# A change to a kernel

A Trainium2 kernel in raw Bass. Each change is traced through the code before it is run; then its result is given, and at the end why.

## The kernel

This version passes the check below. Parts that the changes do not touch are left out, as marked.

~~~python
from contextlib import ExitStack
import numpy as np
import concourse.bass as bass
from concourse import mybir
F32 = mybir.dt.float32
F32R = mybir.dt.float32r
BF16 = mybir.dt.bfloat16
I32 = mybir.dt.int32
U32 = mybir.dt.uint32
ALU = mybir.AluOpType
ACT = mybir.ActivationFunctionType
AX = mybir.AxisListType.X
P = 128
B, S, D = 8, 512, 256
T = B * S
NH, DH = 16, 16
WIN = 64
KD = D // P
NT = S // P
# ... lines 20 to 22 left out
KI, KS_ = I // P, IS // P
EPS = 1e-5
SCALE = DH ** -0.5
NEG = -1e30
HQ = 4
# ... lines 28 to 35 stand in the diff
def three(h_l, h_r, l_l, l_r):
    return ((h_l, h_r), (h_l, l_r), (l_l, h_r))
def wait_alone(eng, tally, sem, value):
    eng.wait_ge(sem, value)
    eng.sem_inc(tally[eng.engine], 1)
def build(nc, d):
    with ExitStack() as ctx:
        def sem(name):
            return ctx.enter_context(nc.semaphore(name))
        def scratch(name, shape):
            return nc.dram_tensor(name, shape, F32).ap()
        d["qk"] = scratch("qk_parts", (B, 4, D, S))
        d["vx"] = scratch("v_ext", (B, S, NH * VW))
        d["ot"] = scratch("attn_t", (B, UB, P, S))
        d["rden"] = scratch("rden", (B, NH, S))
        d["hn"] = scratch("h_rows", (T, D))
        d["ht"] = scratch("h_t", (B, P, 2, KD, S))
# ... lines 53 to 63 stand in the diff
    TT = T // P
    with ExitStack() as ctx:
        def sb(name, shape, dt=F32):
            return ctx.enter_context(nc.sbuf_tensor(name, shape, dt))
        group = sb("group", [P, TT, E, CT], BF16)
        wparts = sb("wparts", [P, TT, E, 3], BF16)
        pm = sb("pm", [P, TT, E], BF16)
        with ExitStack() as inner:
            def sbi(name, shape, dt=F32):
                return inner.enter_context(nc.sbuf_tensor(name, shape, dt))
# ... lines 74 to 85 left out
                    sp.dma_start(blk[:], d["blk"]).then_inc(c_in, 16)
                    sp.dma_start(before[:], d["before"]).then_inc(c_in, 16)
                    sp.wait_ge(c_in, 32)
            output(nc, d, sem, tally, ident, eps, x1, probs)
# ... lines 90 to 96 stand in the diff
        w32 = sb("wqkv", [P, 3, KD, D])
        w_hi = sb("wqkv_hi", [P, 3, KD, D], F32R)
        w_lo = sb("wqkv_lo", [P, 3, KD, D], F32R)
        bv = sb("bv", [P, D])
# ... lines 101 to 108 left out
        qk = sb("qk", [P, 2, 4, KD, S], F32R)
        vx = sb("vx", [P, 2, NT, NH * VW])
        ps_t = ctx.enter_context(nc.psum_tensor("ps_t", [P, KD, S], F32))
        ps_qk = ctx.enter_context(nc.psum_tensor("ps_qk", [P, 4, S], F32))
        ps_v = ctx.enter_context(nc.psum_tensor("ps_v", [P, 2, 2, D], F32))
# ... lines 114 to 116 left out
        ready = sem("p_ready")
# ... lines 118 to 132 left out
        with nc.Block() as block:
            @block.sync
            def _(sp):
                sp.dma_start(ident[:], d["ident"]).then_inc(w_in, 16)
                sp.dma_start(bias[:, 0], d["bq"]).then_inc(w_in, 16)
                sp.dma_start(bias[:, 1], d["bk"]).then_inc(w_in, 16)
                sp.dma_start(bv[:], d["bv"]).then_inc(w_in, 16)
                sp.dma_start(x[:, 0], d["x"][0]).then_inc(x_in[0], 16)
                for n, w in enumerate(("Wq", "Wk", "Wv")):
                    sp.dma_start(w32[:, n], d[w]).then_inc(w_in, 16)
                sp.dma_start(x[:, 1], d["x"][1]).then_inc(x_in[1], 16)
                def step(i, h, more):
                    b = i * 2 + h
                    if more:
# ... lines 147 to 150 left out
                    sp.dma_start(d["qk"][b].rearrange("c (m p) q -> p c m q", p=P),
                                 qk[:, h].bitcast(F32)).then_inc(out_s[h], 16)
                    sp.dma_start(d["vx"][b].rearrange("(t p) n -> p t n", p=P), vx[:, h]).then_inc(out_s[h], 16)
                with sp.Fori(0, B // 2 - 1) as i:
# ... lines 155 to 158 left out
                for h in range(2):
                    sp.wait_ge(out_s[h], 32 * (B // 2))
            @block.gpsimd
            def _(pool):
# ... lines 163 to 169 stand in the diff
                act.activation(w_hi[:], w32[:], ACT.Copy).then_inc(whi, 1)
                act.wait_ge(ready, 2)
                def std_of(b):
                    act.wait_ge(mv_s, b * NT + NT)
                    act.activation(std[:], mv[:, :, 1], ACT.Sqrt, bias=eps[:, 0:1]).then_inc(std_s, 1)
# ... lines 175 to 177 left out
                def qk_hi(b, h, first):
                    for n in range(4):
# ... lines 180 to 183 left out
                        act.activation(qk[:, h, 2 * w, m], ps_qk[:, n], ACT.Identity,
                                       bias=bias[:, w, m:m + 1]).then_inc(qhi_s, 1)
                std_of(0)
                hi_parts(0, 0, True)
                def step(b, h, first, more):
                    if more:
                        std_of(b + 1)
                    qk_hi(b, h, first)
                    if more:
# ... lines 193 to 195 left out
                with act.Fori(1, B // 2 - 1) as i:
# ... lines 197 to 201 left out
            def _(dve):
                dve.wait_ge(whi, 1)
                dve.tensor_tensor(w_lo[:], w32[:], w_hi[:].bitcast(F32), ALU.subtract).then_inc(wlo, 1)
                def norm(i, h, b, first):
# ... lines 206 to 208 left out
                    for t in range(NT):
                        wait_alone(dve, tally, stat_s, b * NT + (t + 1))
# ... lines 211 to 224 left out
                def qkv_parts(b, h, first):
                    for n in range(4):
                        w, m = n // 2, n % 2
                        dve.wait_ge(qhi_s, b * 4 + (n + 1))
                        dve.scalar_tensor_tensor(out=qk[:, h, 2 * w + 1, m], in0=ps_qk[:, n],
                                                 scalar=bias[:, w, m:m + 1], in1=qk[:, h, 2 * w, m].bitcast(F32),
                                                 op0=ALU.add, op1=ALU.subtract).then_inc(qlo_s, 1)
                    for n in range(2):
                        dve.wait_ge(v_s, b * 2 + (n + 1))
                        for k in range(2):
                            t = 2 * n + k
                            last = dve.tensor_tensor(
                                vx[:, h, t].rearrange("p (a c) -> p a c", c=VW)[:, :, 0:DH],
                                ps_v[:, n, k].rearrange("p (a c) -> p a c", c=DH),
                                bv[:].rearrange("p (a c) -> p a c", c=DH), ALU.add)
                        last.then_inc(vev_s, 1)
                dve.wait_ge(ready, 2)
# ... lines 242 to 250 left out
                with dve.Fori(0, B // 2 - 1) as i:
# ... lines 252 to 256 left out
            def _(pe):
                def transposes(b, h, first):
# ... lines 259 to 261 left out
                    for k in range(KD):
                        for t in range(NT):
                            last = pe.transpose(ps_t[:, k, t * P:(t + 1) * P], xn[:, h, t, k * P:(k + 1) * P], ident[:])
                    last.then_inc(tr_s, 1)
                def q_and_k(b, h, first):
                    pe.wait_ge(tlo_s, b + 1)
                    for n in range(4):
# ... lines 269 to 271 left out
                        ms = slice(m * P, (m + 1) * P)
# ... lines 273 to 278 left out
                def v(b, h, first):
                    for n in range(2):
                        if not first:
                            pe.wait_ge(vev_s, b * 2 + (n - 1))
                        for j in range(2):
                            t = 2 * n + j
                            ts = slice(t * P, (t + 1) * P)
# ... lines 286 to 294 left out
                def step(b, h, first, more):
                    q_and_k(b, h, first)
                    if more:
                        transposes(b + 1, 1 - h, False)
                    v(b, h, first)
                step(0, 0, True, True)
                step(1, 1, False, True)
                with pe.Fori(1, B // 2 - 1) as i:
                    step(i * 2, 0, False, True)
# ... lines 304 to 310 stand in the diff
        SL = UB
# ... lines 312 to 335 stand in the diff
        mtlo_s = sem("a_mtlo")
        st_s = sem("a_st")
        exp_s = sem("a_exp")
        av_s = sem("a_av")
# ... lines 340 to 396 stand in the diff
                        m_rows(*after(b, t, 1))
                    if load_next:
# ... lines 399 to 405 stand in the diff
                    for t in range(UB):
                        body(b, t, True)
                for t in range(UB):
                    body(B - 1, t, False)
                store(B - 1, UB - 1)
                for h in range(2):
                    sp.wait_ge(out_s[h], 16 * NU // 2)
            @block.vector
            def _(dve):
# ... lines 415 to 574 stand in the diff
            return ctx.enter_context(nc.sbuf_tensor(name, shape, dt))
        wo32 = sb("wo32", [P, KD, D])
        wo_hi = sb("wo_hi", [P, KD, D], F32R)
        wo_lo = sb("wo_lo", [P, KD, D], F32R)
# ... lines 579 to 582 left out
        ot = sb("ot", [P, 2, KD, S])
# ... lines 584 to 601 left out
        ps_w = ctx.enter_context(nc.psum_tensor("ps_w", [P, 2, 2, D], F32))
        ps_t = ctx.enter_context(nc.psum_tensor("ps_t3", [P, KD, S], F32))
        ps_g = ctx.enter_context(nc.psum_tensor("ps_g", [P, NT, E], F32))
# ... lines 605 to 631 left out
        with nc.Block() as block:
            @block.sync
            def _(sp):
                def load(b, h):
                    for k in range(KD):
                        for u in range(UB // KD):
                            src = d["ot"][b, k * (UB // KD) + u].rearrange("(h r) q -> h r q", r=32)[:, 0:DH]
                            sp.dma_start(ot[u * HQ * DH:(u + 1) * HQ * DH, h, k], src).then_inc(ot_in[h], 16)
                        sp.dma_start(rd[:, h, k], d["rden"][b, k * (NH // KD):(k + 1) * (NH // KD), :].unsqueeze(1)
                                     .to_broadcast([NH // KD, DH, S])).then_inc(ot_in[h], 16)
                    sp.dma_start(x[:, h], d["x"][b]).then_inc(x_in[h], 16)
                for b in range(B):
                    src = d["ot"][b].rearrange("t (h r) q -> t h r q", r=32)[:, :, DH, :]
                    sp.dma_start(den[b * NH:(b + 1) * NH], src).then_inc(den_in, 16)
                for dst, src in ((wo32, "Wo"), (ga32, "gate"), (bo, "bo")):
                    sp.dma_start(dst[:], d[src]).then_inc(w_in, 16)
# ... lines 648 to 652 left out
                def step(b, h, more):
                    if more:
# ... lines 655 to 661 left out
                with sp.Fori(0, B // 2 - 1) as i:
# ... lines 663 to 669 left out
            def _(pool):
# ... lines 671 to 683 left out
                with pool.Fori(1, B // 2) as i:
# ... lines 685 to 687 left out
            def _(act):
# ... lines 689 to 696 left out
                def std_of(b):
                    act.wait_ge(mv_s, b * NT + NT)
                    act.activation(std[:], mv[:, :, 1], ACT.Sqrt, bias=eps[:, 0:1]).then_inc(std_s, 1)
                def rest(b, h, first):
# ... lines 701 to 707 left out
                def step(i, b, h, first, more2, more1):
# ... lines 709 to 712 left out
                    rest(b, h, first)
                step(0, 0, 0, True, True, True)
                step(0, 1, 1, True, True, True)
                with act.Fori(1, B // 2 - 1) as i:
# ... lines 717 to 721 left out
                act.activation(gl[:], gl[:], ACT.Exp).then_inc(ge_s, 1)
            @block.vector
            def _(dve):
# ... lines 725 to 727 left out
                def divide(i, b, h, first):
# ... lines 729 to 731 left out
                    dve.tensor_tensor(on[:, h], ot[:, h], rd[:, h], ALU.mult).then_inc(on_s, 1)
                def residual_norm(b, h, first):
# ... lines 734 to 738 left out
                    for t in range(NT):
                        if t % 2 == 0:
                            wait_alone(dve, tally, x1_s, b * 2 + (t // 2 + 1))
                        dve.bn_stats(stats[:, t], x1[:, b * NT + t, :]).then_inc(stat_s, 1)
                    for t in range(NT):
                        wait_alone(dve, tally, stat_s, b * NT + (t + 1))
# ... lines 745 to 755 left out
                def rest(b, h):
# ... lines 757 to 766 left out
                def step(i, b, h, more2, more1, first=False):
# ... lines 768 to 771 left out
                    rest(b, h)
# ... lines 773 to 776 left out
                with dve.Fori(1, B // 2 - 1) as i:
# ... lines 778 to 785 left out
                dve.tensor_reduce(gmax[:], logits[:].rearrange(flat), AX, ALU.max).then_inc(soft_s, 1)
# ... lines 787 to 790 left out
                dve.tensor_reduce(gs[:], gl[:].rearrange(flat), AX, ALU.add).then_inc(soft_s, 1)
# ... lines 792 to 798 left out
            def _(pe):
                def wo(b, h, first):
                    pe.wait_ge(otlo_s, b + 1)
                    for n in range(2):
                        if not first:
                            pe.wait_ge(x1_s, b * 2 + (n - 1))
                        for j in range(2):
                            ts = slice((2 * n + j) * P, (2 * n + j + 1) * P)
# ... lines 807 to 812 left out
                def transposes(b, h, first):
# ... lines 814 to 816 left out
                    for k in range(KD):
                        for t in range(NT):
                            last = pe.transpose(ps_t[:, k, t * P:(t + 1) * P], hn[:, h, t, k * P:(k + 1) * P], ident[:])
                    last.then_inc(tr_s, 1)
                def gate(b, h, first):
# ... lines 822 to 824 left out
                    for t in range(NT):
                        ts = slice(t * P, (t + 1) * P)
# ... lines 827 to 848 left out
def shared(nc, d, sem, ident, x1, probs, pe_, cur, blk):
    with ExitStack() as ctx:
        def sb(name, shape, dt=F32):
            return ctx.enter_context(nc.sbuf_tensor(name, shape, dt))
# ... lines 853 to 866 left out
        ob = sb("ob", [P, 2, NT, D])
# ... lines 868 to 896 left out
        with nc.Block() as block:
            @block.sync
            def _(sp):
# ... lines 900 to 903 left out
                def step(b, h, more):
# ... lines 905 to 908 left out
                    sp.dma_start(d["out"].rearrange("(b t p) n -> b p t n", t=NT, p=P)[b], ob[:, h]).then_inc(out_s[h], 16)
# ... lines 910 to 944 left out
            def _(dve):
# ... lines 946 to 967 left out
                def step(b, h, first):
# ... lines 969 to 975 left out
                    for t in range(NT):
# ... lines 977 to 979 left out
                        dve.tensor_tensor(ob[:, h, t], ps_y[:, t % 2, 0:D], x1[:, b * NT + t, :], ALU.add).then_inc(yev_s, 1)
# ... lines 981 to 1027 left out
def rank(nc, d, sem, ident, probs, pe_, cur, blk, before, slot1, pm, jt, group, wparts):
    with ExitStack() as ctx:
        def sb(name, shape, dt=F32):
            return ctx.enter_context(nc.sbuf_tensor(name, shape, dt))
# ... lines 1032 to 1049 left out
        with nc.Block() as block:
# ... lines 1051 to 1055 left out
            def _(dve):
                def done(ins):
# ... lines 1058 to 1110 left out
def experts(nc, d, sem, tally, ident, pm, group, wparts):
# ... lines 1112 to 1114 left out
    with ExitStack() as ctx:
        def sb(name, shape, dt=F32):
            return ctx.enter_context(nc.sbuf_tensor(name, shape, dt))
# ... lines 1118 to 1148 left out
        const = sem("e_const")
# ... lines 1150 to 1171 left out
        def loop(eng, body, peel_first=True):
            body(0, 0, True, True)
            body(1, 1, False, True)
            with eng.Fori(1, E // 2 - 1) as i:
                body(i * 2, 0, False, True)
                body(i * 2 + 1, 1, False, True)
            body(E - 2, 0, False, True)
            body(E - 1, 1, False, False)
        def steps_of(w):
            return -(-(w + 1) * KD * I // STEP)
        with nc.Block() as block:
# ... lines 1183 to 1198 left out
            def _(pool):
                def gather(e, s):
                    if not (isinstance(e, int) and e == 0):
                        wait_alone(pool, tally, tr_s, e)
                    wait_alone(pool, tally, idx_s, e + 1)
# ... lines 1204 to 1207 left out
                def body(e, s, first, more):
                    for m in range(KI):
                        pool.wait_ge(hhi_s, e * KI + (m + 1))
                        pool.tensor_tensor(h_lo[:, m], h32[:, m % 2], h_hi[:, m].bitcast(F32), ALU.subtract).then_inc(hlo_s, 1)
                        if m == 4 and more:
                            gather(e + 1, 1 - s)
                    for c in range(CT):
                        wait_alone(pool, tally, ys_s, e * CT + (c + 1))
                        if c == 0 and not first:
                            wait_alone(pool, tally, sc_s, e * (16 * CT))
                        pool.indirect_dma_start(d["out"], bass.IndirectOffsetOnAxis(ap=idx[:, s, c:c + 1], axis=0),
                                                ys[:, s, c], None, compute_op=ALU.add).then_inc(sc_s, 16)
# ... lines 1220 to 1222 left out
            def _(act):
# ... lines 1224 to 1236 left out
                def body(e, s, first, more):
                    for m in range(KI):
                        act.wait_ge(gu_s, e * KI + (m + 1))
                        if not (first and m < 2):
                            act.wait_ge(h_s, e * KI + (m - 1))
                        act.activation(ge[:, m % 2], ps_gu[:, m % 2, 0], ACT.Gelu).then_inc(gelu_s, 1)
                        if more:
                            if m == 0 and not first:
                                act.wait_ge(y_s, e * CT)
                            w_part(e + 1, 1 - s, m)
                        act.wait_ge(h_s, e * KI + (m + 1))
                        if m == 0 and not first:
                            act.wait_ge(y_s, e * CT)
                        act.activation(h_hi[:, m], h32[:, m % 2], ACT.Copy).then_inc(hhi_s, 1)
                    for c in range(CT):
                        act.wait_ge(y_s, e * CT + (c + 1))
                        if c == 0:
                            act.wait_ge(wt_s, e + 1)
                            if not first and not (isinstance(e, int) and e == 1):
                                act.wait_ge(sc_s, e * (16 * CT) - 16 * CT)
                        act.activation(ys[:, s, c], ps_y[:, c % 2, 0:D], ACT.Copy, scale=wt[:, s, c:c + 1]).then_inc(ys_s, 1)
                        if c == 1 and more:
                            x_hi(e + 1)
                loop(act, body)
            @block.vector
            def _(dve):
                dve.wait_ge(c_in, 32)
                dve.tensor_copy(iota[:], iota32[:]).then_inc(const, 1)
                dve.tensor_copy(ids[:], ids32[:]).then_inc(const, 1)
                dve.wait_ge(const, 2)
# ... lines 1267 to 1307 left out
                def body(e, s, first, more):
                    for m in range(KI):
                        dve.wait_ge(gelu_s, e * KI + (m + 1))
                        if not (first and m < 2):
                            dve.wait_ge(hlo_s, e * KI + (m - 1))
                        dve.tensor_tensor(h32[:, m % 2], ge[:, m % 2], ps_gu[:, m % 2, 1], ALU.mult).then_inc(h_s, 1)
                        if more:
                            if m == 0:
                                if first:
                                    pass
                                list_rhs(e + 1)
                                one_hot(e + 1, 0, False)
                            elif m < HC:
                                one_hot(e + 1, m, False)
                            if m == 4:
                                list_out(e + 1, 1 - s, first)
                            w_part(e + 1, 1 - s, m)
                    if more:
                        x_lo(e + 1)
                loop(dve, body)
            @block.tensor
            def _(pe):
# ... lines 1330 to 1344 left out
                pe.wait_ge(const, 2)
# ... lines 1346 to 1348 left out
                def body(e, s, first, more):
                    pe.wait_ge(wlo_s, e * KI + KI)
                    pe.wait_ge(xlo_s, e + 1)
                    for m in range(KI):
                        if not (first and m < 2):
                            pe.wait_ge(h_s, e * KI + (m - 1))
                        for n in range(2):
                            c = 0
                            for k in range(KD):
                                for l, r in three(up(w_hi, s, n, k, m), xt_hi[:, k], up(w_lo, s, n, k, m), xt_lo[:, k]):
                                    last = pe.matmul(ps_gu[:, m % 2, n], l, r, start=c == 0, stop=c == 3 * KD - 1)
                                    c += 1
                        last.then_inc(gu_s, 1)
                        if m == 4 and more:
                            list_product(e + 1, False)
                    for t in range(CT):
                        if not (first and t < 2):
                            pe.wait_ge(ys_s, e * CT + (t - 1))
                        ts = slice(t * P, (t + 1) * P)
                        c = 0
                        for k in range(KI):
                            if t == 0:
                                pe.wait_ge(hlo_s, e * KI + (k + 1))
                            for l, r in three(h_hi[:, k, ts], down(w_hi, s, k), h_lo[:, k, ts], down(w_lo, s, k)):
                                last = pe.matmul(ps_y[:, t % 2, 0:D], l, r, start=c == 0, stop=c == 3 * KI - 1)
                                c += 1
                        last.then_inc(y_s, 1)
                        if t == 1 and more:
                            pe.wait_ge(lst_s, e + 2)
                            transposes(e + 1)
                loop(pe, body)
_OUT = ((B, S, D), "float32")
def _mask():
# ... lines 1382 to 1384 left out
    first = np.where(near | (p == 0) | (c == 0), 0.0, NEG)
    c = np.arange(2 * P)[None]
    rest = np.where((c >= p) & (c <= p + 2 * WIN), 0.0, NEG)
    return np.concatenate([first, rest], 1).astype(np.float32)
def _layouts(a):
    def rows(w):
# ... lines 1391 to 1431 left out
~~~

## The check

Each version is built for the chip and then run in the instruction-level simulator with its race detector on. The run must end, and the outputs must be finite and agree with the reference within bounds. A version can fail by a data race, a semaphore race, a deadlock, NaN or inf, wrong values, a read of memory that it has not written, or a refusal by the build. The simulator fills memory that was never written with NaN and refuses most reads of bytes that still belong to an earlier tile.

## Change 1, to the kernel above

~~~diff
--- before.py
+++ after.py
@@ -28,8 +28,8 @@
 UB = NH // HQ
 NU = B * UB
 VW = 32
-ROWS = 50
-M_ROW = 48
+TERMS = 3 * DH
+M_ROW = 96
 LO = [0] + [P * i - WIN for i in range(1, NT)]
 HI = [S] + [min(P * i + P + WIN, S) for i in range(1, NT)]
 W = [h - l for l, h in zip(LO, HI)]
@@ -53,11 +53,13 @@
         ident = ctx.enter_context(nc.sbuf_tensor("ident", [P, P], F32))
         bias = ctx.enter_context(nc.sbuf_tensor("bias_qk", [P, 2, KD], F32))
         eps = ctx.enter_context(nc.sbuf_tensor("eps", [P, 1], F32))
-        tally = {nc.vector.engine: sem("tally_dve"), nc.gpsimd.engine: sem("tally_pool")}
+        tally = {nc.vector.engine: sem("tally_dve"), nc.gpsimd.engine: sem("tally_pool"),
+                 nc.sync.engine: sem("tally_sp")}
         att = ctx.enter_context(ExitStack())
-        ks = att.enter_context(nc.sbuf_tensor("ks", [ROWS, UB, HQ, S], F32R))
-        project(nc, d, sem, tally, ident, bias, eps, ks)
-        attend(nc, d, sem, tally, ident, ks)
+        ks = att.enter_context(nc.sbuf_tensor("ks", [P, UB, HQ, S], F32R))
+        qs = att.enter_context(nc.sbuf_tensor("qs", [P, UB, HQ, S], F32R))
+        project(nc, d, sem, tally, ident, bias, eps, ks, qs)
+        attend(nc, d, sem, tally, ident, ks, qs)
         att.close()
         mlp(nc, d, sem, tally, ident, eps)
 def mlp(nc, d, sem, tally, ident, eps):
@@ -90,7 +92,7 @@
             shared(nc, d, sem, ident, x1, probs, seg, cur, blk)
             rank(nc, d, sem, ident, probs, seg, cur, blk, before, slot1, pm, jt, group, wparts)
         experts(nc, d, sem, tally, ident, pm, group, wparts)
-def project(nc, d, sem, tally, ident, bias, eps, ks):
+def project(nc, d, sem, tally, ident, bias, eps, ks, qs):
     with ExitStack() as ctx:
         def sb(name, shape, dt=F32):
             return ctx.enter_context(nc.sbuf_tensor(name, shape, dt))
@@ -163,7 +165,12 @@
                 pool.memset(vx[:], 1.0).then_inc(ready, 1)
                 pool.memset(eps[:], EPS).then_inc(ready, 1)
                 pool.wait_ge(ready, 2)
-                pool.memset(ks[32:ROWS].bitcast(F32), 1.0)
+                pool.memset(qs[:].bitcast(F32), 0.0).then_inc(ready, 1)
+                pool.wait_ge(ready, 3)
+                pool.memset(ks[:].bitcast(F32), 0.0).then_inc(ready, 1)
+                pool.wait_ge(ready, 4)
+                pool.memset(ks[M_ROW:M_ROW + 2].bitcast(F32), 1.0).then_inc(ready, 1)
+                pool.wait_ge(ready, 5)
             @block.scalar
             def _(act):
                 act.wait_ge(w_in, 16 * 7)
@@ -304,7 +311,7 @@
                     step(i * 2 + 1, 1, False, True)
                 step(B - 2, 0, False, True)
                 step(B - 1, 1, False, False)
-def attend(nc, d, sem, tally, ident, ks):
+def attend(nc, d, sem, tally, ident, ks, qs):
     with ExitStack() as ctx:
         def sb(name, shape, dt=F32):
             return ctx.enter_context(nc.sbuf_tensor(name, shape, dt))
@@ -312,24 +319,25 @@
         ident16 = sb("ident16", [P, P], BF16)
         m32 = sb("mask32", [P, S + 2 * P])
         mask = sb("mask16", [P, S + 2 * P], BF16)
-        qs = sb("qs", [ROWS, SL, HQ, S], F32R)
-        vx = sb("vxu", [P, 2, NT, HQ * VW])
+        vx = sb("vxu", [P, SL, NT, HQ * VW])
         mx = sb("mx", [P, 2, HQ, NT])
         nm = sb("nm", [P, 2, HQ * NT])
         mt = sb("mt", [HQ * NT, 2, 2, P], F32R)
-        pt = [sb(f"pt{i}", [P, 2, HQ, W[i] + (i > 0)]) for i in range(NT)]
+        L0, LW = W[NT - 1], W[NT - 1] + 2 * (NT - 1)
+        pt = [sb(f"pt{i}", [P, 2, HQ, W[i] if i < NT - 1 else LW]) for i in range(NT)]
         on = sb("on", [P, 2, S])
-        ps_s = ctx.enter_context(nc.psum_tensor("ps_s", [P, 2, 2, S], F32))
+        ps_s = ctx.enter_context(nc.psum_tensor("ps_s", [P, 2, 2 * S], F32))
         ps_p = ctx.enter_context(nc.psum_tensor("ps_p", [P, 2, S], F32))
         ps_m = ctx.enter_context(nc.psum_tensor("ps_m", [P, S], F32))
         ps_o = ctx.enter_context(nc.psum_tensor("ps_o", [P, S], F32))
         c_in = sem("a_c_in")
         const = sem("a_const")
         qk_in = [sem(f"a_qk_in{s}") for s in range(SL)]
-        v_in = [sem("a_v_in0"), sem("a_v_in1")]
+        v_in = [sem(f"a_v_in{s}") for s in range(SL)]
         m_in = [sem(f"a_m_in{s}") for s in range(SL)]
         sc_s = sem("a_sc")
         mx_s = sem("a_mx")
+        mk_s = sem("a_mk")
         neg_s = sem("a_neg")
         mtr_s = sem("a_mtr")
         mthi_s = sem("a_mthi")
@@ -340,57 +348,55 @@
         sel_s = sem("a_sel")
         nrm_s = sem("a_nrm")
         out_s = [sem("a_out0"), sem("a_out1")]
-        GJ = HQ // 2 * NT
-        SJ = HQ * NT
-        EJ = SJ + HQ
-        EOF = [0] + [HQ * (i + 2) for i in range(NT)]
+        GROUPS = [(0, h, 2) for h in range(0, HQ, 2)] + [(j, 0, HQ) for j in range(1, NT)]
+        TJOBS = [(0, h, 1) for h in range(HQ)] + [(i, h, 2) for i in range(1, NT) for h in range(0, HQ, 2)]
+        GJ, SJ = len(GROUPS), len(TJOBS)
+        EOF = [sum(j[0] < i for j in TJOBS) for i in range(NT + 1)]
         N0 = P + WIN
-        def loop(eng, body):
-            with eng.Fori(0, B - 1) as b:
-                for t in range(UB):
-                    body(b, t, True)
-            for t in range(UB):
-                body(B - 1, t, t < UB - 2)
         def after(b, t, n):
             return b + (t + n) // UB, (t + n) % UB
+        def key0(t):
+            slot = ps_s[:, (t * GJ + GJ - 1) % 2].rearrange("p (h q) -> p h q", h=HQ)
+            return slot[:, :, L0:LW].rearrange("p h (j o) -> p h j o", o=2)[:, :, :, 0]
         with nc.Block() as block:
             @block.gpsimd
             def _(pool):
-                def load_v(b, t):
-                    pool.dma_start(vx[:, t % 2], d["vx"][b].rearrange("(t p) n -> p t n", p=P)[:, :, t * HQ * VW:(t + 1) * HQ * VW]).then_inc(v_in[t % 2], 16)
                 def window(b, t, i):
-                    wait_alone(pool, tally, exp_s, b * (UB * EJ) + (t * EJ + EOF[i + 1]))
+                    wait_alone(pool, tally, exp_s, b * (UB * SJ) + (t * SJ + EOF[i + 1]))
                     for lo, hi, sign in ((0, P, 1), (P, W[i], -1)):
                         part = pt[i][:, t % 2, :, lo:hi]
                         last = pool.affine_select(out=part, in_=part, pattern=[[0, HQ], [sign, hi - lo]],
                                                   compare_op=ALU.is_ge, fill=0.0, base=0, channel_multiplier=-sign)
                     last.then_inc(sel_s, 1)
-                for t in range(2):
-                    load_v(0, t)
-                def body(b, t, more):
-                    for i in range(1, NT):
-                        window(b, t, i)
-                    if more:
-                        pool.wait_ge(av_s, b * UB + (t + 1))
-                        load_v(*after(b, t, 2))
-                loop(pool, body)
+                with pool.Fori(0, B) as b:
+                    for t in range(UB):
+                        for i in range(1, NT):
+                            window(b, t, i)
             @block.sync
             def _(sp):
                 sp.dma_start(m32[:], d["mask"]).then_inc(c_in, 16)
                 def load(b, t):
-                    for part, row, dst in ((0, 0, qs), (0, 16, qs), (1, 32, qs), (2, 0, ks), (3, 16, ks), (2, 32, ks)):
-                        src = d["qk"][b, part, t * HQ * DH:(t + 1) * HQ * DH, :].rearrange("(h c) q -> c h q", c=DH)
-                        sp.dma_start(dst[row:row + DH, t].bitcast(F32), src).then_inc(qk_in[t], 16)
+                    def heads(part):
+                        return d["qk"][b, part, t * HQ * DH:(t + 1) * HQ * DH, :].rearrange("(h c) q -> c h q", c=DH)
+                    for row, part, dst in QK_ROWS:
+                        sp.dma_start(dst[row:row + DH, t].bitcast(F32), heads(part)).then_inc(qk_in[t], 16)
+                QK_ROWS = [(DH * r, part, dst) for dst, parts in ((qs, (0, 0, 1)), (ks, (2, 3, 2)))
+                           for r, part in enumerate(parts)]
+                def load_v(b, t):
+                    src = d["vx"][b].rearrange("(t p) n -> p t n", p=P)
+                    sp.dma_start(vx[:, t], src[:, :, t * HQ * VW:(t + 1) * HQ * VW]).then_inc(v_in[t], 16)
                 def m_rows(b, t):
                     sp.wait_ge(mtlo_s, b * UB + (t + 1))
                     for c in range(2):
                         dst = qs[M_ROW + c:M_ROW + c + 1, t].rearrange("o h (j q) -> o (h j) q", q=P)
                         sp.dma_start(dst.bitcast(F32), mt[:, t % 2, c].bitcast(F32)).then_inc(m_in[t], 16)
                 def store(b, t):
-                    sp.wait_ge(nrm_s, b * UB + (t + 1))
+                    wait_alone(sp, tally, nrm_s, b * UB + (t + 1))
                     sp.dma_start(d["ot"][b, t], on[:, t % 2]).then_inc(out_s[t % 2], 16)
                 for t in range(UB):
                     load(0, t)
+                for t in range(UB):
+                    load_v(0, t)
                 m_rows(0, 0)
                 def body(b, t, load_next, first=False):
                     if load_next or t < UB - 1:
@@ -399,7 +405,10 @@
                         sp.wait_ge(st_s, b * (UB * SJ) + (t + 1) * SJ)
                         load(b + 1, t)
                     if not first:
-                        store(*after(b, t, -1))
+                        pb, pt_ = after(b, t, -1)
+                        store(pb, pt_)
+                        if load_next or t == 0:
+                            load_v(pb + 1, pt_)
                 for t in range(UB):
                     body(0, t, True, t == 0)
                 with sp.Fori(1, B - 1) as b:
@@ -415,160 +424,165 @@
                 dve.wait_ge(c_in, 16)
                 dve.tensor_copy(mask[:], m32[:]).then_inc(const, 1)
                 dve.tensor_copy(ident16[:], ident[:]).then_inc(const, 1)
-                def maxima(b, t):
-                    for g in range(GJ):
-                        j, a = g // 2, g % 2
+                def maxima(b, t, fresh):
+                    for g, (j, h, n) in enumerate(GROUPS):
                         dve.wait_ge(sc_s, b * (UB * GJ) + (t * GJ + g + 1))
-                        w = W[j] + (j > 0)
-                        if g == 0 and not (isinstance(b, int) and b == 0 and t < 2):
+                        if g == 0 and not fresh:
                             dve.wait_ge(neg_s, b * UB + (t - 1))
-                        dve.tensor_reduce(mx[:, t % 2, 2 * a:2 * a + 2, j], ps_s[:, g % 2, :, 0:w], AX,
-                                          ALU.max).then_inc(mx_s, 1)
+                        tile = ps_s[:, (t * GJ + g) % 2].rearrange("p (h q) -> p h q", h=n)[:, :, 0:W[j]]
+                        dve.tensor_reduce(mx[:, t % 2, h:h + n, j], tile, AX,
+                                          ALU.max).then_inc(mx_s if g < GJ - 1 else mk_s, 1)
+                    dve.wait_ge(mx_s, b * (UB * GJ) + (t * GJ + GJ - 1))
+                    dve.wait_ge(mk_s, b * UB + (t + 1))
+                    others = mx[:, t % 2, :, 1:NT]
+                    dve.tensor_tensor(others, others, key0(t), ALU.max).then_inc(mx_s, 1)
                     dve.wait_ge(mx_s, b * (UB * GJ) + (t + 1) * GJ)
-                    if not (isinstance(b, int) and b == 0 and t < 2):
+                    if not fresh:
                         dve.wait_ge(mtr_s, b * UB + (t - 1))
                     dve.tensor_scalar(nm[:, t % 2], mx[:, t % 2].rearrange("p h j -> p (h j)"), -1.0, None,
                                       ALU.mult).then_inc(neg_s, 1)
-                def m_lo(b, t):
+                def m_lo(b, t, fresh):
                     dve.wait_ge(mtr_s, b * UB + (t + 1))
-                    if not (isinstance(b, int) and b == 0 and t < 2):
+                    if not fresh:
                         pb, pt_ = after(b, t, -2)
                         dve.wait_ge(m_in[pt_], pb * 32 + 32)
                     dve.tensor_copy(mt[:, t % 2, 0], ps_m[0:HQ * NT, 0:P]).then_inc(mthi_s, 1)
                     dve.wait_ge(mthi_s, b * UB + (t + 1))
                     dve.tensor_tensor(mt[:, t % 2, 1], ps_m[0:HQ * NT, 0:P], mt[:, t % 2, 0].bitcast(F32),
                                       ALU.subtract).then_inc(mtlo_s, 1)
-                maxima(0, 0)
-                maxima(0, 1)
-                m_lo(0, 0)
-                def body(b, t, more):
-                    if more or t == UB - 2:
-                        m_lo(*after(b, t, 1))
-                    if more:
-                        maxima(*after(b, t, 2))
+                maxima(0, 0, True)
+                maxima(0, 1, True)
+                m_lo(0, 0, True)
                 for t in range(UB):
-                    body(0, t, True)
+                    m_lo(*after(0, t, 1), t == 0)
+                    maxima(*after(0, t, 2), False)
                 with dve.Fori(1, B - 1) as b:
                     for t in range(UB):
-                        body(b, t, True)
-                for t in range(UB):
-                    body(B - 1, t, t < UB - 2)
+                        m_lo(*after(b, t, 1), False)
+                        maxima(*after(b, t, 2), False)
+                for t in range(UB - 1):
+                    m_lo(B - 1, t + 1, False)
+                    if t < UB - 2:
+                        maxima(B - 1, t + 2, False)
             @block.scalar
             def _(act):
-                def out_rows(b, t):
+                def out_rows(b, t, fresh):
                     act.wait_ge(av_s, b * UB + (t + 1))
-                    if not (isinstance(b, int) and b == 0 and t < 2):
+                    if not fresh:
                         act.wait_ge(out_s[t % 2], b * (16 * UB // 2) + 16 * (t // 2))
                     act.activation(on[:, t % 2], ps_o[:], ACT.Copy).then_inc(nrm_s, 1)
-                def body(b, t, first):
-                    for n in range(SJ):
-                        i, h = n // HQ, n % HQ
+                def body(b, t, fresh, late):
+                    for n, (i, h, nh) in enumerate(TJOBS):
                         act.wait_ge(st_s, b * (UB * SJ) + (t * SJ + n + 1))
-                        if n == 0 and not (isinstance(b, int) and b == 0 and t < 2):
+                        if n == 0 and not fresh:
                             act.wait_ge(av_s, b * UB + (t - 1))
-                        w = W[i] + 1 if i else N0
-                        act.activation(pt[i][:, t % 2, h, 0:w], ps_p[:, n % 2, 0:w], ACT.Exp, scale=SCALE).then_inc(exp_s, 1)
-                        if i == 0:
-                            act.activation(pt[0][0:1, t % 2, h, N0:S], ps_p[0:1, n % 2, N0:S], ACT.Exp,
-                                           scale=SCALE).then_inc(exp_s, 1)
-                        if n == SJ // 2 and not first:
-                            out_rows(*after(b, t, -1))
+                        act.activation(pt[i][:, t % 2, h:h + nh],
+                                       ps_p[:, n % 2].rearrange("p (h q) -> p h q", h=nh)[:, :, 0:pt[i].shape[3]],
+                                       ACT.Exp, scale=SCALE).then_inc(exp_s, 1)
+                        if n == 1 and late:
+                            ob, ot = after(b, t, -2)
+                            out_rows(ob, ot, isinstance(b, int) and t < UB)
                 for t in range(UB):
-                    body(0, t, t == 0)
+                    body(0, t, t < 2, t >= 2)
                 with act.Fori(1, B) as b:
                     for t in range(UB):
-                        body(b, t, False)
-                out_rows(B - 1, UB - 1)
+                        body(b, t, False, True)
+                out_rows(B - 1, UB - 2, False)
+                out_rows(B - 1, UB - 1, False)
             @block.tensor
             def _(pe):
                 def score_job(b, t, g, free):
-                    j, a = g // 2, g % 2
+                    j, h0, nh = GROUPS[g]
                     if g == 0:
                         pe.wait_ge(qk_in[t], b * 96 + 96)
                     if free:
                         pe.wait_ge(mx_s, b * (UB * GJ) + (t * GJ + g - 1))
-                    for c in range(2):
-                        h = 2 * a + c
+                    for c in range(nh):
+                        h = h0 + c
                         q = qs[0:M_ROW, t, h, j * P:(j + 1) * P]
                         m_off = 0 if j == 0 else S
-                        out = ps_s[:, g % 2, c, 0:W[j]]
+                        tile = ps_s[:, (t * GJ + g) % 2].rearrange("p (h q) -> p h q", h=nh)[:, c]
+                        out = tile[:, 0:W[j]]
                         pe.matmul(out, ident16[:], mask[:, m_off:m_off + W[j]], start=True, stop=False, skip_group_check=True)
                         last = pe.matmul(out, q, ks[0:M_ROW, t, h, LO[j]:HI[j]], start=False, stop=True, skip_group_check=True)
-                        if j > 0:
-                            last = pe.matmul(ps_s[:, g % 2, c, W[j]:W[j] + 2], q, ks[0:M_ROW, t, h, 0:2],
-                                             start=False, stop=True, skip_group_check=True)
+                        if j == NT - 1:
+                            for o in range(1, NT):
+                                last = pe.matmul(tile[:, L0 + 2 * o - 2:L0 + 2 * o], qs[0:M_ROW, t, h, o * P:(o + 1) * P],
+                                                 ks[0:M_ROW, t, h, 0:2], start=False, stop=True, skip_group_check=True)
                     last.then_inc(sc_s, 1)
                 def st_job(b, t, n, free):
-                    i, h = n // HQ, n % HQ
+                    i, h0, nh = TJOBS[n]
                     if n == 0:
                         pe.wait_ge(m_in[t], b * 32 + 32)
                     if free:
-                        done = [EOF[j] + (k + 1) * (2 if j == 0 else 1) for j in range(NT) for k in range(HQ)]
-                        pe.wait_ge(exp_s, b * (UB * EJ) + (t * EJ + (done[n - 2] if n > 1 else done[n - 2] - EJ)))
-                    k = ks[:, t, h, i * P:(i + 1) * P]
+                        pe.wait_ge(exp_s, b * (UB * SJ) + (t * SJ + n - 1))
+                    for c in range(nh):
+                        h = h0 + c
+                        k = ks[:, t, h, i * P:(i + 1) * P]
+                        out = ps_p[:, n % 2].rearrange("p (h q) -> p h q", h=nh)[:, c]
+                        if i == 0:
+                            pe.matmul(out[:, 0:N0], ident16[:], mask[:, 0:N0], start=True, stop=False, skip_group_check=True)
+                            last = pe.matmul(out, k, qs[:, t, h], start=False, stop=True, skip_group_check=True)
+                        else:
+                            last = pe.matmul(out[:, 0:W[i]], k, qs[:, t, h, LO[i]:HI[i]], start=True, stop=True,
+                                             skip_group_check=True)
+                        if i == NT - 1:
+                            for o in range(1, NT):
+                                last = pe.matmul(out[:, L0 + 2 * o - 2:L0 + 2 * o], ks[:, t, h, o * P:(o + 1) * P],
+                                                 qs[:, t, h, 0:2], start=False, stop=True, skip_group_check=True)
+                    last.then_inc(st_s, 1)
+                def times_v(b, t, i, first):
                     if i == 0:
-                        out = ps_p[:, n % 2, 0:N0]
-                        pe.matmul(out, ident16[:], mask[:, 0:N0], start=True, stop=False, skip_group_check=True)
-                        pe.matmul(out, k, qs[:, t, h, 0:N0], start=False, stop=True, skip_group_check=True)
-                        last = pe.matmul(ps_p[:, n % 2, N0:S], k, qs[:, t, h, N0:S], start=False, stop=True,
-                                         skip_group_check=True)
+                        pe.wait_ge(exp_s, b * (UB * SJ) + (t + 1) * SJ)
+                        pe.wait_ge(v_in[t], b * 16 + 16)
+                        if not first:
+                            pe.wait_ge(nrm_s, b * UB + t)
                     else:
-                        pe.matmul(ps_p[:, n % 2, 0:W[i]], k, qs[:, t, h, LO[i]:HI[i]], start=True, stop=True,
-                                  skip_group_check=True)
-                        last = pe.matmul(ps_p[:, n % 2, W[i]:W[i] + 2], k, qs[:, t, h, 0:2], start=False, stop=True,
-                                         skip_group_check=True)
-                    last.then_inc(st_s, 1)
-                def times_v(b, t, first):
-                    pe.wait_ge(sel_s, b * (UB * (NT - 1)) + (t + 1) * (NT - 1))
-                    pe.wait_ge(v_in[t % 2], b * (16 * UB // 2) + 16 * (t // 2 + 1))
+                        pe.wait_ge(sel_s, b * (UB * (NT - 1)) + (t * (NT - 1) + i))
+                    n = N0 if i == 0 else W[i]
+                    for h in range(HQ):
+                        last = pe.matmul(ps_o[32 * h:32 * h + 32, LO[i]:LO[i] + n], vx[:, t, i, h * VW:(h + 1) * VW],
+                                         pt[i][:, t % 2, h, 0:n], start=i == 0, stop=True, skip_group_check=True)
+                    for h in range(HQ):
+                        rows = slice(32 * h, 32 * h + 32)
+                        v = vx[:, t, i, h * VW:(h + 1) * VW]
+                        if i == 0:
+                            last = pe.matmul(ps_o[rows, N0:S], v[0:1], pt[0][0:1, t % 2, h, N0:S], start=False, stop=True,
+                                             skip_group_check=True)
+                        else:
+                            last = pe.matmul(ps_o[rows, 0:1], v, pt[NT - 1][:, t % 2, h, L0 + 2 * i - 2:L0 + 2 * i - 1], start=False, stop=True,
+                                             skip_group_check=True)
+                    if i == NT - 1:
+                        last.then_inc(av_s, 1)
+                def max_rows(b, t, first):
+                    pe.wait_ge(neg_s, b * UB + (t + 1))
                     if not first:
-                        pe.wait_ge(nrm_s, b * UB + t)
-                    for i in range(NT):
-                        for part in ("window", "rest"):
-                            for h in range(HQ):
-                                rows = slice(32 * h, 32 * h + 32)
-                                v = vx[:, t % 2, i, h * VW:(h + 1) * VW]
-                                p_ = pt[i][:, t % 2, h]
-                                if part == "window":
-                                    n = N0 if i == 0 else W[i]
-                                    last = pe.matmul(ps_o[rows, LO[i]:LO[i] + n], v, p_[:, 0:n], start=i == 0, stop=True,
-                                                     skip_group_check=True)
-                                elif i == 0:
-                                    last = pe.matmul(ps_o[rows, N0:S], v[0:1], p_[0:1, N0:S], start=False, stop=True,
-                                                     skip_group_check=True)
-                                else:
-                                    last = pe.matmul(ps_o[rows, 0:1], v, p_[:, W[i]:W[i] + 1], start=False, stop=True,
-                                                     skip_group_check=True)
-                    last.then_inc(av_s, 1)
-                def max_rows(b, t):
-                    pe.wait_ge(neg_s, b * UB + (t + 1))
-                    if not (isinstance(b, int) and b * UB + t == 0):
                         pe.wait_ge(mtlo_s, b * UB + t)
                     pe.transpose(ps_m[0:HQ * NT, 0:P], nm[:, t % 2], ident[:]).then_inc(mtr_s, 1)
-                pe.wait_ge(const, 2)
-                for t in range(2):
-                    for g in range(GJ):
-                        score_job(0, t, g, t > 0 or g > 1)
-                max_rows(0, 0)
-                def body(b, t, more, first=False):
+                def body(b, t, more, first=False, second=False):
                     for g in range(GJ):
                         if more:
                             score_job(*after(b, t, 2), g, True)
                         for n in (2 * g, 2 * g + 1):
                             st_job(b, t, n, not first or n > 1)
-                        if g == 1 and (more or t == UB - 2):
-                            max_rows(*after(b, t, 1))
-                        if g == GJ // 2 and not first:
-                            pb, pt_ = after(b, t, -1)
-                            times_v(pb, pt_, isinstance(b, int) and b == 0 and t == 1)
+                        if g == 0 and (more or t == UB - 2):
+                            max_rows(*after(b, t, 1), False)
+                        if g > 0 and not first:
+                            times_v(*after(b, t, -1), g - 1, second)
+                pe.wait_ge(const, 2)
+                for t in range(2):
+                    for g in range(GJ):
+                        score_job(0, t, g, t > 0 or g > 1)
+                max_rows(0, 0, True)
                 for t in range(UB):
-                    body(0, t, True, t == 0)
+                    body(0, t, True, t == 0, t == 1)
                 with pe.Fori(1, B - 1) as b:
                     for t in range(UB):
                         body(b, t, True)
                 for t in range(UB):
                     body(B - 1, t, t < UB - 2)
-                times_v(B - 1, UB - 1, False)
+                for i in range(NT):
+                    times_v(B - 1, UB - 1, i, False)
 def output(nc, d, sem, tally, ident, eps, x1, probs):
     with ExitStack() as ctx:
         def sb(name, shape, dt=F32):
~~~

### Trace

1. Hunks in order.
 - Constants: `ROWS` goes, `M_ROW` becomes 96, `TERMS` is unused.
 - `build`: adds `tally_sp`; `ks` and `qs` become [P, 4, 4, 512] F32R, both outside `project`.
 - `project`: Pool memsets for `qs`, `ks` and `ks[96:98]`, with `ready` up to 5.
 - `attend` tensors: `vx` has 4 slots, `pt` new widths, `ps_s` [P, 2, 1024], new semaphore `mk_s`.
 - Tables `GROUPS`, `TJOBS`, `EOF`, and `key0`.
 - Pool: loses the `vx` loads. SP: gains `load_v`, and `store` uses `wait_alone`.
 - DVE: wider maxima and a `key0` max. ACT: wider exp, `out_rows` delayed by two units.
 - PE: new score, transposed-score and AV schedules.

2. Numbers. LO = 0, 64, 192, 320; W = 512, 256, 256, 192; L0 = 192, LW = 198. `GROUPS` is (0,0,2), (0,2,2), (1,0,4), (2,0,4), (3,0,4), so GJ = 5. `TJOBS` is four single-head jobs plus six double ones, so SJ = 10 and EOF = 0, 4, 6, 8, 10. PE runs `2 * g, 2 * g + 1` over five g, giving ten jobs. The counts agree.

3. Space. PSUM: `ps_s` takes 8 KiB (4 banks), `ps_p` 2, `ps_m` 1, `ps_o` 1, so exactly 8. SBUF in `attend`: 64 KiB for ks and qs, about 38.3 for pt, 8 for vx, 4 for on, and a few small ones, near 121 KiB. `project` grows by 32 KiB. Its printed tensors are 64 + 18 + 1 + 32 + 16 = 131 KiB, and the rest are left out, so the total cannot be formed. About 77 KiB remains for them below 208.

4. Are rows of `qs` and `ks` read before being written? Scores read 0:96 and transposed scores read all 128. The loads fill 0:48 (q hi, hi, lo against k hi, lo, hi, three correct products). `m_rows` fills 96 and 97 of qs. The rest holds zero from `pool.memset(qs[:].bitcast(F32), 0.0)` and its ks twin, and ks rows 96 and 97 hold 1.0. The overlapping ks memsets have `pool.wait_ge(ready, 4)` between them. `ready` reaches 2 before Pool goes on, so printed waits for 2 are still met by the first two memsets. Closed by the memsets; start partition 96 is a quadrant start.

5. Does one head's start flag damage another's scores in `ps_s`? For j >= 1 two heads share a bank. Head 0 runs mask (start), scores, and for j = 3 three two-column products at 192:198, all before head 1's start. The Trainium skill's PSUM page says `first_mm` clears bits and not data, so head 0's finished values stay. Columns 192:198 have clear bits after the head's own start and are overwritten. No output crosses a bank: heads are 256 or 512 columns wide at multiples of that.

6. Slot reuse in `ps_s`. Job J uses slot J % 2, and 20 jobs per batch keeps parity. `mx_s` rises 4 times for g = 0..3, then once for the `key0` max. Job (t+1, 0) waits for 5(t+1) - 1, which is group 3 done. Job (t+1, 1) reuses the slot of group 4 and waits for 5(t+1), which only the key0 instruction supplies, after `dve.wait_ge(mk_s, ...)`. Job (t+1, 2) waits for group 0 of its own unit. Could PE write the bank under the key0 read? No: that last increment closes it.

7. Is `key0` legal and right? It yields [P, 4, 3] from columns 192, 194, 196, the products of query tiles 1..3 with key 0. `others` is [P, 4, 3] in SBUF, so one PSUM input only. The writers of `others` (groups 2, 3, 4) are awaited by `mx_s` +4 and `mk_s`. The reductions spanning two banks are fine: the advanced page allows one instruction to read several banks.

8. DVE order and coverage. Maxima of units 0 and 1, then m_lo(u+1), maxima(u+2). The last Fori trip (6, 3) gives m_lo(7,0), maxima(7,1). The tail gives m_lo(7,1), maxima(7,2), m_lo(7,2), maxima(7,3), m_lo(7,3). All 32 units occur once. nm slot reuse waits `mtr_s` >= u-1, mt slot reuse waits `m_in` of u-2.

9. `ps_p`. i = 0: mask on 0:192 with start, then the full 512-column product, which accumulates on 0:192 and overwrites the clear remainder. i = 1, 2: 256 columns written, 256 read. i = 3: 192 plus six, and exp reads 198. No stale column. Job n waits `exp_s` >= 10t + n - 1, the count after job n-2, and at n = 0 it is 10t - 1, again correct. Exp now covers rows 1..127 of tile 0 at 192:512, unmasked. Could it overflow? Those are raw scores minus the row maximum, scaled by 0.25, of the same kind the windows already take before selection. Only `pt[0][0:1]` is read there. The inputs are not printed, so a small risk stays.

10. `times_v`. Part i = 0 waits exp_s for all ten jobs, `v_in[t]` and nrm_s. Window start at 0:192 clears each head's quadrant, the rest at 192:512 overwrites, and later i accumulate on set bits. i = 1 reads `pt[3]` column 192 before Pool finishes window 3. Pool writes 0:128 and 128:192 of each head, PE reads 192, 194, 196. Disjoint bytes; exp of job 9 precedes by the wait at i = 0. The window part itself waits `sel_s` >= 3t + i. Closed.

11. Does the delayed `out_rows` deadlock? ACT in body(u) at n = 1 runs out_rows(u-2) after av_s >= u-1, which PE reached at g = 4 of body(u-1). PE in body(u) at g = 1 waits nrm_s >= u-1. It has already issued jobs 0 and 1, so ACT can get there. Unit 0 uses `second` to skip. At the end ACT runs out_rows for units 30 and 31, and PE's unit 31 waits 31. No cycle.

12. SP. In body(u): m_rows(u+1), load(u+4) after st_s of u, store(u-1) waiting nrm_s >= u, load_v(u+3). That nrm comes from ACT body(u+1), n = 1, needing jobs 0 and 1 of u+1. These need m_in of u+1, issued just before, and PE's preceding score_job(u+3), loaded in body(u-1). SP therefore advances. Trip u = 1: store(0,0) waits 1, met in ACT body 2, whose m rows were issued in the same SP body. In the last batch `load_next or t == 0` loads v(7,3) and nothing of batch 8.

13. `load_v` overwrites vx slot of unit u-1. It follows nrm_s(u-1), which follows av_s(u-1), which follows all AV reads. `v_in[t]` expects 16 per batch, one DMA each, and the next is issued only after PE passed its wait. qk_in gets six DMAs, 96. `on` slot reuse: out_rows(b, t) waits 32b + 16(t // 2), the preceding stores on that slot, and the first two units are fresh.

14. `max_rows` moved to g = 0: it waits neg_s >= u+2, whose scores were issued in PE body(u-1), and mtlo_s >= u+1, whose m_lo(u) precedes. DVE's maxima(u+1) does not depend on anything PE issues after this point. Closed.

15. Weighing. No fault is found. The riskiest new access is the `key0` read in `ps_s`, closed by the fifth `mx_s` increment. Next comes the early read of `pt[3]` beside Pool's selection, closed by disjoint columns and the exp_s wait. Residual doubts are the unseen project tensors and the wider exp. The forecast is that it passes.

Verdict before the run: it passes the check (chance of passing: 80 in 100).

### Result

The version passed the check.

## Why change 1 passed

A near version was refused by the build:

~~~text
AssertionError: Memset output 0 (qs) accesses 96 partitions starting at partition 32; an SBUF/PSUM operand of a non-DMA instruction must start at partition 0 (up to 128 partitions), 64 (up to 64) or 32 or 96 (up to 32)
  line 1435, in program: build(nc, d)
  line 60, in build: project(nc, d, sem, tally, ident, bias, eps, ks, qs)
  line 162, in project: @block.gpsimd
  line 167, in _: pool.memset(qs[32:P].bitcast(F32), 0.0).then_inc(ready, 1)
~~~

From that version to this one (the hunks that bear on the fault; 13 others are left out):

~~~diff
--- before.py
+++ after.py
@@ -165,7 +166,7 @@
                 pool.memset(eps[:], EPS).then_inc(ready, 1)
                 pool.wait_ge(ready, 2)
-                pool.memset(qs[32:P].bitcast(F32), 0.0).then_inc(ready, 1)
+                pool.memset(qs[:].bitcast(F32), 0.0).then_inc(ready, 1)
                 pool.wait_ge(ready, 3)
-                pool.memset(ks[32:P].bitcast(F32), 0.0).then_inc(ready, 1)
+                pool.memset(ks[:].bitcast(F32), 0.0).then_inc(ready, 1)
                 pool.wait_ge(ready, 4)
                 pool.memset(ks[M_ROW:M_ROW + 2].bitcast(F32), 1.0).then_inc(ready, 1)
~~~

The easiest place to break is the filling of the new 128-partition operands. Scores read `qs[0:M_ROW, ...]` and `ks[0:M_ROW, ...]`. Transposed scores read all rows. The loads fill only rows 0 to 47, and `m_rows` fills qs rows 96 and 97.

The rest must be zero, which `pool.memset(qs[:].bitcast(F32), 0.0)` and its `ks` twin provide. Each starts at partition 0 and covers 128. The ones go to `ks[M_ROW:M_ROW + 2]`, partitions 96 and 97, within the 32 allowed from 96. `pool.wait_ge(ready, 4)` orders them after the zeros.

The near version wrote `qs[32:P]`, which is 96 partitions from start 32. The message gives the deciding rule: start 0 allows up to 128, 64 up to 64, 32 or 96 up to 32. The build stopped at that first memset. `ks[32:P]` has the same shape but was not reached, so its refusal is not run. The whole-tensor form removes both. The rows it additionally zeroes are overwritten by DMA in `attend`, a later block.

The near version's 13 other differing hunks are not printed here and were not run. The passing run shows no fault in their replacements.

On a chip. No chip run of this version is shown, and a pass in the simulator leaves that open.

The trace in hindsight. The forecast was right. Step 4 bears most on the near version: it shows full coverage, the wait at 4 and start 96. It tests the start only for 96 and never the partition count allowed from it. Steps 6 and 11 recount correctly: the fifth `mx_s` increment guards the `key0` bank, and `out_rows` closes no cycle.

Step 3 is false in one number: "about 38.3 for pt". The four tensors take 16384 + 8192 + 8192 + 6336 = 39104 bytes, 38.19 KiB. Its total near 121 KiB stands.

Step 3 rested on left-out `project` tensors and step 9 on unprinted inputs. The pass settles both doubts for this check: space suffices and the wider exp spoils no output. Nothing reads rows 1 to 127 of `pt[0]` at columns 192 to 511.

To carry over. When a compute operand or its memset grows to cover more partitions, check the start and the count together: 96 partitions may not start at 32, while the whole tensor from 0 may. Then check that every row the matmuls read is filled by a memset or a load.
